# A change to a kernel

A Trainium2 kernel in raw Bass. Each change is traced through the code before it is run; then its result is given, and at the end why.

## The inputs

From the reference program:

~~~python
kernel_name = 'mk_decoder_postln_d2_seqx_r8_53abc7'
~~~

The reference program's inputs, by name, type and shape:

~~~text
x: float32 [32, 64, 256]
ctx_2048: float32 [32, 64, 256]
L0_attn_Wq: float32 [256, 256]
L0_attn_Wk: float32 [256, 256]
L0_attn_Wv: float32 [256, 256]
L0_attn_Wo: float32 [256, 256]
L0_attn_gamma: float32 [16]
L0_attn_beta: float32 [16]
L0_xattn_q_w: float32 [256, 256]
L0_xattn_q_b: float32 [256]
L0_xattn_k_w: float32 [256, 256]
L0_xattn_k_b: float32 [256]
L0_xattn_v_w: float32 [256, 256]
L0_xattn_v_b: float32 [256]
L0_xattn_k_img_w: float32 [256, 256]
L0_xattn_k_img_b: float32 [256]
L0_xattn_v_img_w: float32 [256, 256]
L0_xattn_v_img_b: float32 [256]
L0_xattn_o_w: float32 [256, 256]
L0_xattn_o_b: float32 [256]
L0_xattn_norm_q_w: float32 [256]
L0_xattn_norm_k_w: float32 [256]
L0_xattn_norm_k_img_w: float32 [256]
L0_ffn_Wg: float32 [16, 256]
L0_ffn_W1: float32 [16, 176, 256]
L0_ffn_W3: float32 [16, 176, 256]
L0_ffn_W2: float32 [16, 256, 176]
L0_ffn_Ws1: float32 [352, 256]
L0_ffn_Ws3: float32 [352, 256]
L0_ffn_Ws2: float32 [256, 352]
L1_attn_Wq: float32 [256, 256]
L1_attn_Wk: float32 [256, 64]
L1_attn_Wv: float32 [256, 64]
L1_attn_Wo: float32 [256, 256]
L1_xattn_Wq: float32 [256, 256]
L1_xattn_Wk: float32 [256, 256]
L1_xattn_Wv: float32 [256, 256]
L1_ffn_rw1: float32 [256, 128]
L1_ffn_rw2: float32 [128, 8]
L1_ffn_w1: float32 [8, 256, 1024]
L1_ffn_b1: float32 [8, 1024]
L1_ffn_w2: float32 [8, 1024, 256]
L1_ffn_b2: float32 [8, 256]
~~~

## The kernel

This version passes the check below. Parts that the changes do not touch are left out, as marked.

~~~python
import concourse.bass as bass
from concourse import mybir
from contextlib import ExitStack
import numpy as np
F32 = mybir.dt.float32
BF16 = mybir.dt.bfloat16
U32 = mybir.dt.uint32
ACT = mybir.ActivationFunctionType
ALU = mybir.AluOpType
AX = mybir.AxisListType.X
BATCH, SEQ, DIM = 32, 64, 256
TOKENS = BATCH * SEQ
P = 128
TILES = TOKENS // P
TG = 4
GROUPS = TILES // TG
# ... lines 17 to 23 left out
E1, I1, TOP1 = 8, 1024, 2
# ... lines 25 to 29 left out
    def __init__(self, sem, k=0):
        self.sem, self.k = sem, k
# ... lines 32 to 42 left out
        last = nc.tensor.matmul(dst, stills[i], movings[i], start=i == 0, stop=i == n - 1)
# ... lines 44 to 46 left out
class Count:
    primed, base = False, 0
    def __init__(self, es, nc, name, per=1, step=1):
        self.sem, self.per, self.step = es.enter_context(nc.semaphore(name)), per, step
        self.total = PAIRS * per * step
    def at(self, i, k=0):
# ... lines 53 to 64 left out
        engine = self.uses[i][1]
# ... lines 66 to 76 left out
PAIRS = TILES // 2
PTOK = 2 * P
RG = 4
def pair_tiles(p):
    return slice(2 * p, 2 * p + 2)
# ... lines 82 to 92 left out
def layer0(nc, es, io, fx):
    PJ, SB, OB = fx.PJ, fx.SB, fx.OB
    X, XTA = fx.X, fx.XT
# ... lines 96 to 142 left out
    def sem(name):
        return es.enter_context(nc.semaphore("l0_" + name))
    def count(name, per=1, step=1):
# ... lines 146 to 156 left out
    with ExitStack() as mem:
        def sb(name, shape):
            return mem.enter_context(nc.sbuf_tensor("l0_" + name, shape, F32))
# ... lines 160 to 166 left out
        XTIN, CT = sb("XTIN", [P, KC, GTOK]), sb("CT", [P, KC, GTOK])
# ... lines 168 to 176 left out
        XT = sb("XT", [P, KC, PTOK])
# ... lines 178 to 182 left out
        with nc.Block() as block:
            @block.sync
            def _(sp):
# ... lines 186 to 189 left out
                def load(g):
                    if g:
                        pj.wait_full(sp, ("la_v", g - 1, 1))
                    sp.dma_start(XTIN[:], io["xT"][:, g * GTOK:(g + 1) * GTOK].rearrange(
                        "(m p) t -> p m t", p=P)).then_inc(ld_xt.sem, 16)
                    if g:
                        pj.wait_full(sp, ("xa_v", g - 1, 1))
                    sp.dma_start(CT[:], io["cT"][:, g * GTOK:(g + 1) * GTOK].rearrange(
                        "(m p) t -> p m t", p=P)).then_inc(ld_c.sem, 16)
                    sp.dma_start(X[:, g * TG:(g + 1) * TG, :], io["x"][g * GTOK:(g + 1) * GTOK, :].rearrange(
                        "(t p) d -> p t d", p=P)).then_inc(ld_x.sem, 16)
# ... lines 201 to 215 left out
            def _(pool):
# ... lines 217 to 225 left out
                own = Steps(sem("pool_steps"))
# ... lines 227 to 351 left out
            def _(dve):
                own = Steps(sem("dve_steps"))
# ... lines 354 to 443 left out
                def softmax(j, which):
                    for r in which:
                        if r == 0:
                            dve.wait_ge(xs_full.sem, xs_full.at(j))
                        src = SB[r][:].rearrange("p (c k) -> p c k", k=SEQ)
# ... lines 449 to 686 left out
class Route:
    def __init__(self, es, nc, mem, kept, x, e, k, groups, slot_tiles):
        self.e, self.k, self.groups, self.slot_tiles = e, k, groups, slot_tiles
        sb = lambda n, shape, dt=F32: mem.enter_context(nc.sbuf_tensor(x + n, shape, dt))
        self.prob = sb("prob", [P, TILES, e])
        self.masked = sb("masked", [P, TILES, e])
# ... lines 693 to 703 stand in the diff
        self.pos, self.wt = kept
        self.past, self.own, self.low, self.lim = (sb(n, [P, e]) for n in ("past", "own", "low", "lim"))
        self.need, self.key, self.exp, self.rank, self.after = (sb(n, [P, 1]) for n in
                                                                ("need", "key", "exp", "rank", "after"))
        self.diag, self.less = sb("diag", [P, P]), sb("less", [P, P])
        self.vals, self.req, self.last = sb("vals", [P, 3, slot_tiles]), sb("req", [P, TILES]), sb("last", [P, 1])
        self.table = sb("table", [P, 3, slot_tiles], I32)
        self.tslot, self.texp, self.tneed = (self.table[:, i, :] for i in range(3))
        self.ready = sb("ready", [P, TILES], I32)
        sem = lambda n: es.enter_context(nc.semaphore(x + n))
        self.shifted, self.exped = sem("shifted"), sem("exped")
        self.counted = sem("counted")
        self.placed = sem("placed")
        self.steps = Steps(sem("steps"))
# ... lines 718 to 720 left out
    def on_pe(self, nc, pe, before, ones, rank_bank, total_bank):
        pe.wait_ge(self.steps.sem, self.hot_step)
# ... lines 723 to 725 left out
        nc.tensor.matmul(total_bank[:, 0:n], ones[:], flat, start=True, stop=True).then_inc(self.counted, 1)
    def ranks(self, do, dve, nc, value, rank, n, c1, c2, tri):
# ... lines 728 to 733 left out
        do(dve, nc.vector.tensor_reduce(rank, c1, AX, ALU.add))
    def on_dve(self, nc, dve, logits, tri, last_first, thresholds, rank_bank, total_bank, meanwhile=None):
        do, e, k, v = self.steps, self.e, self.k, nc.vector
        one = self.one[:]
# ... lines 738 to 743 stand in the diff
        do(dve, v.tensor_tensor(self.prob[:], self.prob[:], over(one, e), ALU.mult))
        value = self.prob[:]
        if self.groups:
# ... lines 747 to 753 left out
            split = lambda x: x.rearrange("p t (g j) -> p (t g) j", j=per)
# ... lines 755 to 759 left out
        index = last_first.unsqueeze(1).broadcast_to([P, TILES, e])
        for i in range(k):
            hot = self.hot[:, i]
# ... lines 763 to 771 left out
            if i < k - 1:
                do(dve, v.scalar_tensor_tensor(out=self.masked[:], in0=hot, scalar=-4.0, in1=value, op0=ALU.mult,
                                               op1=ALU.add))
                value = self.masked[:]
        self.hot_step = do.k
        if meanwhile:
# ... lines 778 to 806 stand in the diff
            do(dve, v.tensor_tensor(self.pick[:], self.hot[:, i], self.slot[:], ALU.mult))
            do(dve, v.tensor_reduce(self.posf[:, :, i], self.pick[:], AX, ALU.add))
        v.tensor_copy(self.pos[:], self.posf[:]).then_inc(self.placed, 1)
    def order_on_dve(self, nc, dve, slot_no, ident, tile_row, key_bank, table_bank, fill=None, fills=((), ())):
        do, e, v, n = self.steps, self.e, nc.vector, self.slot_tiles
# ... lines 812 to 824 stand in the diff
                                       op1=ALU.add))
        do(dve, v.scalar_tensor_tensor(out=self.key[:], in0=self.past[:, e - 1:e], scalar=float(TILES * P),
                                       in1=self.key[:], op0=ALU.mult, op1=ALU.add))
        do(dve, v.tensor_scalar(self.diag[:], ident, self.key[:, 0:1], None, ALU.mult))
# ... lines 829 to 844 left out
        v.tensor_copy(self.table[:].rearrange("p i n -> p (i n)"), table_bank[:, 0:3 * n]).then_inc(self.placed, 1)
    def order_on_pe(self, nc, pe, ones, key_bank, table_bank, between=None):
        pe.wait_ge(self.steps.sem, self.key_step)
        nc.tensor.matmul(key_bank[:, 0:P], ones[:], self.diag[:], start=True, stop=True).then_inc(self.counted, 1)
        if between:
            between()
# ... lines 851 to 864 stand in the diff
        do(dve, v.tensor_reduce(self.last[0:TILES, :], req_bank[0:TILES, 0:P], AX, ALU.max))
        do(dve, v.tensor_scalar(self.diag[0:TILES, 0:TILES], ident[0:TILES, 0:TILES], self.last[0:TILES, 0:1], None,
                                ALU.mult))
        self.ready_step = do.k
        dve.wait_ge(self.counted, 5)
        v.tensor_copy(self.ready[:], ready_bank[:, 0:TILES]).then_inc(self.placed, 1)
    def ready_on_pe(self, nc, pe, ones, ident, req_bank, ready_bank):
        pe.wait_ge(self.steps.sem, self.req_step)
        nc.tensor.transpose(req_bank[0:TILES, 0:P], self.req[:], ident[:]).then_inc(self.counted, 1)
        pe.wait_ge(self.steps.sem, self.ready_step)
# ... lines 875 to 889 stand in the diff
    return ahead is None or ahead >= k
def moe0(nc, es, io, fx):
# ... lines 892 to 895 left out
    with ExitStack() as mem:
        def sb(name, shape, dt=F32):
            return mem.enter_context(nc.sbuf_tensor("m0_" + name, shape, dt))
        def sem(name):
            return es.enter_context(nc.semaphore("m0_" + name))
# ... lines 901 to 909 left out
        BT, BH, BU, BY = fx.PJ, fx.SB[0:2], fx.SB[2:4], fx.OB
        ld_sh, ld_w, padded = sem("ld_sh"), sem("ld_w"), sem("padded")
        sh_full, sh_used, sh_h = sem("sh_full"), sem("sh_used"), sem("sh_h")
        z_full, z_used = sem("z_full"), sem("z_used")
        sent, in_place, z_added = [sem(f"sent{b}") for b in range(2)], sem("in_place"), sem("z_added")
        slots, rows_out = (x.rearrange("(s p) d -> p s d", p=P) for x in (fx.xs, fx.ys))
# ... lines 916 to 919 left out
        y_full, y_used = sem("y_full"), sem("y_used")
        stored = [sem(f"stored{b}") for b in range(2)]
        with nc.Block() as block:
            @block.sync
            def _(sp):
                for b in range(2):
                    sp.sem_inc(stored[b], 16)
# ... lines 927 to 931 left out
                for c, lo, n, e, at in ((0, 0, P, 0, 0), (1, 0, KI, 0, P), (1, KI, P - KI, 1, 0), (2, 0, HS - 2 * P, 1, P - KI)):
                    sp.dma_start(S2[lo:lo + n, c, :], io["w2"][at:at + n, E0 + e, :]).then_inc(ld_sh, 16)
# ... lines 934 to 939 left out
                def slot(j):
                    return sp.value_load(r.tslot[0:1, bass.ds(j, 1)], min_val=0, max_val=NT - 1)
                def load(j, b):
                    need, s = sp.value_load(r.tneed[0:1, bass.ds(j, 1)], min_val=1, max_val=TILES), slot(j)
                    sp.wait_ge(t_full, j + 1)
                    sp.wait_ge(in_place, need)
                    sp.dma_start(XG[:, b, :].unsqueeze(1), slots[:, bass.ds(s, 1), :]).then_inc(ld_x[b], 16)
                for j in range(7):
                    load(j, j % 4)
                def step(j, b, ahead):
                    if follows(ahead, 7):
                        load(j + 7, (b + 3) % 4)
# ... lines 952 to 955 left out
            def _(pool):
# ... lines 957 to 969 left out
                def landed(t):
                    pool.wait_ge(sent[t % 2], 16 * TOP0 * (t // 2 + 1))
                    pool.sem_inc(in_place, 1)
# ... lines 973 to 986 left out
            def _(act):
# ... lines 988 to 1020 left out
                def step(j, b, ahead):
                    if follows(ahead, 3):
                        rows(j + 3, b + 3)
                    if follows(ahead, 2):
                        silu(j + 2, b + 2)
                    if follows(ahead, 1):
                        turned_product(j + 1, b + 1)
                    store(j, b)
# ... lines 1029 to 1036 left out
            def _(dve):
# ... lines 1038 to 1059 left out
                def step(j, b, ahead):
                    if follows(ahead, 2):
                        product(j + 2, b + 2)
                    dve.wait_ge(y_full, j + 1)
                    dve.wait_ge(stored[b % 2], 8 * (j + (2 - b % 2)))
                    nc.vector.tensor_copy(Y[:, b % 2, :], BY[b % 2][:, 0:DIM]).then_inc(y_used, 1)
# ... lines 1066 to 1069 left out
            def _(pe):
# ... lines 1071 to 1120 left out
                def step(j, b, ahead):
                    if follows(ahead, 3):
                        rows(j + 3, (b + 3) % 4)
                    if follows(ahead, 2):
                        gate_up(j + 2, b + 2)
                    if follows(ahead, 1):
                        turn_product(j + 1, b + 1)
                    e = expert(j)
                    if not follows(ahead, 2):
                        pe.wait_ge(y_used, j - 1)
                    pe.wait_ge(ht_used, j + 1)
                    nc.tensor.matmul(BY[b % 2][:, 0:DIM], HT[:, b % 2, 0, :], W2A[:, bass.ds(e, 1), :],
                                     start=True, stop=False)
                    nc.tensor.matmul(BY[b % 2][:, 0:DIM], HT[:, b % 2, 1, :], W2B[:, bass.ds(e, 1), :],
                                     start=False, stop=True).then_inc(y_full, 1)
# ... lines 1136 to 1146 left out
def layer1(nc, es, io, fx):
    PJ, SB, OB, X = fx.PJ, fx.SB, fx.OB, fx.X
# ... lines 1149 to 1169 left out
    def sem(name):
        return es.enter_context(nc.semaphore("l1_" + name))
    def count(name, per=1, step=1):
# ... lines 1173 to 1185 left out
    with ExitStack() as mem:
        def sb(name, shape, dt=F32):
            return mem.enter_context(nc.sbuf_tensor("l1_" + name, shape, dt))
# ... lines 1189 to 1191 left out
        CT, GA = sb("CT", [P, KC, TOKENS]), sb("GA", [P, 2, 2, TOP0, DIM])
        par, quarter = sb("par", [P, 2]), sb("quarter", [P, 4])
        one_hot, past = sb("one_hot", [P, P], BF16), sb("past", [P, SEQ], BF16)
        XT, XTX, XTR = (sb(n, [P, KC, PTOK]) for n in ("XT", "XTX", "XTR"))
# ... lines 1196 to 1204 left out
        SS, R = sb("SS", [P, 2, 2, H32]), sb("R", [P, 2, 2, H32])
# ... lines 1206 to 1208 left out
        with nc.Block() as block:
# ... lines 1210 to 1218 left out
            def _(pool):
                own = Steps(sem("pool_steps"))
                def gather(p, t):
                    if p >= 2 and t == 0:
                        pool.wait_ge(ln_stats[0].sem, ln_stats[0].at(p - 2))
                    for k in range(TOP0):
                        pool.indirect_dma_start(
                            out=GA[:, p % 2, t, k, :], out_offset=None, in_=fx.ys,
                            in_offset=bass.IndirectOffsetOnAxis(ap=fx.pos0[:, 2 * p + t, k:k + 1], axis=0),
# ... lines 1228 to 1389 left out
            def _(dve):
                own = Steps(sem("dve_steps"))
# ... lines 1392 to 1419 left out
                def softmax(i, which):
                    dve.wait_ge(s_full.sem, s_full.at(i))
                    for r in which:
                        src = SB[r][:].rearrange("p (c k) -> p c k", k=SEQ)
# ... lines 1424 to 1427 left out
                def outputs(p, full, done, to, sums, h, d):
                    for t in range(2):
                        dve.wait_ge(full.sem, full.at(p, t))
                        got = OB[t][:, 0:h * (d + 1)].rearrange("p (n s w) -> p n s w", s=2, w=d + 1)
                        total = sums[:, t].rearrange("p (n s) -> p n s", s=2)
# ... lines 1433 to 1503 left out
            def _(pe):
# ... lines 1505 to 1669 left out
                pj.wait_emptied(pe, ("r1_h", PAIRS - 1))
                for t in range(2):
                    last = nc.tensor.matmul(pj.bank(use)[:, t * E1:(t + 1) * E1],
                                            HR[:, (TILES - 2 + t) * P:(TILES - 1 + t) * P], rw2[:], start=True, stop=True)
                last.then_inc(pj.full, 1)
def moe1(nc, es, io, fx):
# ... lines 1676 to 1682 stand in the diff
        def sem(name):
            return es.enter_context(nc.semaphore("m1_" + name))
# ... lines 1685 to 1718 stand in the diff
                for b in range(2):
                    sp.sem_inc(stored[b], 16)
                sp.wait_ge(fx.slots_zeroed1, 32)
                for dst, src in ((b1T, io["b1T"]), (eye, io["eye"])):
                    sp.dma_start(dst[:], src).then_inc(ld_s, 16)
                sp.dma_start(b2[0:E2, :], io["b2"]).then_inc(ld_s, 16)
                for e in range(E1):
                    sp.dma_start(w2[:, e], io["m1_w2"][:, e]).then_inc(ld_w2[e // 2], 16)
                def slot(j):
                    return sp.value_load(r.tslot[0:1, bass.ds(j, 1)], min_val=0, max_val=NS - 1)
                def load(j, b):
                    need, s = sp.value_load(r.tneed[0:1, bass.ds(j, 1)], min_val=1, max_val=TILES), slot(j)
                    sp.wait_ge(t_full, j + 1)
                    sp.wait_ge(in_place, need)
                    sp.dma_start(XG[:, b, :].unsqueeze(1), slots[:, bass.ds(s, 1), :]).then_inc(ld_x[b], 16)
                def load_w1(j, b, freed=None):
                    e = sp.value_load(r.texp[0:1, bass.ds(j, 1)], min_val=0, max_val=E1 - 1)
                    if freed is not None:
                        sp.wait_ge(h_gelu, freed)
                    sp.dma_start(w1[:, b].unsqueeze(2), io["m1_w1"][:, :, bass.ds(e, 1), :]).then_inc(ld_w1[b], 16)
                    sp.dma_start(b1[:, b].unsqueeze(1), io["b1T"][:, bass.ds(e, 1), :]).then_inc(ld_w1[b], 16)
# ... lines 1740 to 1780 stand in the diff
                                out=GA[:, t, k, :], out_offset=None, in_=fx.ys1,
                                in_offset=bass.IndirectOffsetOnAxis(ap=fx.pos1[:, t, k:k + 1], axis=0),
                            ).then_inc(gathered[p % AHEAD], 16)
                def norm_root(p):
                    pool.wait_ge(moments, p + 1)
                    own(pool, nc.gpsimd.tensor_scalar(rs[:, pair_tiles(p)], mv[:, pair_tiles(p), 1], EPS_LN, None, ALU.add))
                    nc.gpsimd.tensor_tensor(rs[:, pair_tiles(p)], rs[:, pair_tiles(p)],
                                            fx.neghalf[:, 0:1].broadcast_to([P, 2]), ALU.pow).then_inc(root, 1)
                def write(p):
                    pool.wait_ge(normed, p + 1)
                    pool.dma_start(io["out"][2 * p * P:2 * (p + 1) * P, :].rearrange("(t p) d -> p t d", p=P),
                                   X[:, pair_tiles(p)]).then_inc(written, 16)
                pool.wait_ge(r.placed, 3)
                for p in range(PAIRS + 2):
                    if p < PAIRS:
# ... lines 1796 to 1812 stand in the diff
                def gelu(j, b):
                    for i in range(2):
# ... lines 1815 to 1820 left out
                def step(j, b, ahead):
                    if follows(ahead, 2):
                        rows(j + 2, b)
                    if follows(ahead, 1):
                        gelu(j + 1, b + 1)
                    act.wait_ge(y_full, j + 1)
                    act.wait_ge(stored[b % 2], 8 * (j + (2 - b % 2)))
                    nc.scalar.activation(Y[:, b % 2, :], BY[b % 2][:, 0:DIM], ACT.Copy).then_inc(y_used, 1)
                rows(0, 0)
                rows(1, 1)
                gelu(0, 0)
# ... lines 1832 to 1849 stand in the diff
                    weight = r.wt[:, :, k].unsqueeze(2).broadcast_to([P, TILES, E1])
                    for lo, x, op in ((0, used[:, k].unsqueeze(1).broadcast_to([P, TILES, E1]), ALU.add),
                                      (E1, r.hot[:, k], ALU.subtract)):
                        out = AC[:, :, lo:lo + E1]
# ... lines 1854 to 1856 left out
                        do(dve, nc.vector.tensor_tensor(term[:], x, weight, ALU.mult))
                        if k == 0:
                            do(dve, nc.vector.tensor_scalar(out, term[:], -1.0, None, ALU.mult))
# ... lines 1860 to 1874 stand in the diff
                        last = nc.vector.tensor_scalar(X[:, t, :], X[:, t, :], mv[:, t, 0:1], rs[:, t:t + 1],
# ... lines 1876 to 1882 stand in the diff
                            last = nc.vector.scalar_tensor_tensor(
                                out=X[:, t, :], in0=GA[:, t, k, :], scalar=fx.wt1[:, t, k:k + 1], in1=X[:, t, :],
                                op0=ALU.mult, op1=ALU.add)
# ... lines 1886 to 1894 left out
                finish(PAIRS - 1)
            @block.tensor
            def _(pe):
# ... lines 1898 to 1936 stand in the diff
                    pe.wait_ge(ld_x[b], 4 * (j - b) + 16)
                    for m in range(KC):
                        last = nc.tensor.transpose(BT[b % 2][:, m * P:(m + 1) * P],
                                                   XG[:, b, m * P:(m + 1) * P], fx.ident[:])
                    last.then_inc(t_full, 1)
                def up(j, b):
                    pe.wait_ge(t_used, j + 1)
                    pe.wait_ge(ld_w1[b], 8 * (j - b) + 32)
                    for i in range(2):
                        pe.wait_ge(h_gelu, 2 * j + i + 1)
                        for c in range(HC):
                            for m in range(KC):
                                lo = (i * HC + c) * P
# ... lines 1950 to 1953 left out
                def step(j, b, ahead):
                    if follows(ahead, 2):
                        rows(j + 2, (b + 2) % 4)
                    if follows(ahead, 1):
                        up(j + 1, (b + 1) % 4)
                    e = expert(j)
                    for i in range(2):
                        pe.wait_ge(h_gelu, 2 * j + i + 3)
                        for c in range(i * HC, (i + 1) * HC):
# ... lines 1963 to 1975 stand in the diff
    es = ExitStack()
    with es:
        fx = Fixed()
        def sb(name, shape):
            return es.enter_context(nc.sbuf_tensor(name, shape, F32))
        banks = [es.enter_context(nc.psum_tensor(f"bank{i}", [P, 512], F32)) for i in range(8)]
        fx.PJ, fx.SB, fx.OB = banks[0:2], banks[2:6], banks[6:8]
        fx.ident, fx.ones = sb("ident", [P, P]), sb("ones", [P, P])
        fx.cmask = sb("cmask", [P, SEQ])
        fx.cneg = sb("cneg", [P, SEQ])
        fx.hm16 = sb("hm16", [P, 8])
        fx.hm8 = sb("hm8", [P, 16])
        fx.neghalf, fx.epsln, fx.epsrms = sb("neghalf", [P, 1]), sb("epsln", [P, 1]), sb("epsrms", [P, 1])
        fx.NS0 = (TOKENS * TOP0 + E0 * (P - 1)) // P
        fx.NS1 = (TOKENS * TOP1 + E1 * (P - 1)) // P
        rows = fx.NS0 * P
        fx.xs, fx.ys = (nc.dram_tensor(n, (rows, DIM), F32).ap() for n in ("xs", "ys"))
        fx.xs1, fx.ys1 = (nc.dram_tensor(n, (rows, DIM), F32).ap() for n, rows in
                          (("xs1", fx.NS1 * P), ("ys1", fx.NS1 * P)))
        fx.tri = sb("tri", [P, NGRP, NGRP])
        fx.last_first = sb("last_first", [P, E0])
        fx.before = sb("before", [P, P])
        fx.thresholds = sb("thresholds", [P, TILES])
        fx.tile_row = sb("tile_row", list(io["tile_row"].shape))
        fx.slot_no = sb("slot_no", [P, 2])
        fx.zeros = sb("zeros", [P, DIM])
        fx.slots_zeroed = es.enter_context(nc.semaphore("slots_zeroed"))
        fx.slots_zeroed1 = es.enter_context(nc.semaphore("slots_zeroed1"))
        fx.LG, fx.LG1 = sb("LG", [P, TILES, E0]), sb("LG1", [P, TILES, E1])
        (fx.pos0, fx.wt0), (fx.pos1, fx.wt1) = (
            (es.enter_context(nc.sbuf_tensor(n + "pos", [P, TILES, k], U32)), sb(n + "wt", [P, TILES, k]))
            for n, k in (("r0_", TOP0), ("r1_", TOP1)))
        fx.ready = es.enter_context(nc.semaphore("constants"))
        fx.READY = 15 * 16
        with nc.Block() as block:
            @block.scalar
            def _(act):
                for dst, src in ((fx.ident, io["ident"]), (fx.ones, io["ones"]), (fx.cmask, io["cmask"]), (fx.cneg, io["cneg"]),
# ... lines 2014 to 2016 left out
                                 (fx.thresholds, io["thresholds"]), (fx.tile_row, io["tile_row"]), (fx.zeros, io["zeros"])):
                    act.dma_start(dst[:], src).then_inc(fx.ready, 16)
        fx.X = sb("X", [P, TILES, DIM])
        with ExitStack() as turned:
            fx.XT = turned.enter_context(nc.sbuf_tensor("XT", [P, KC, TOKENS], F32))
# ... lines 2022 to 2025 left out
def layouts(a):
# ... lines 2027 to 2048 left out
    ar["last_first"] = np.tile(np.arange(E0, 0, -1, dtype=f), (P, 1))
    ar["tri"] = np.tile((e[None, :] < e[:, None]).astype(f), (P, 1, 1))
    t = np.arange(P)
    ar["before"] = (t[:, None] < t[None, :]).astype(f)
    ar["thresholds"] = np.tile(np.arange(TILES, dtype=f) * P, (P, 1))
# ... lines 2054 to 2064 left out
    w2 = np.concatenate([a["L0_ffn_W2"], a["L0_ffn_Ws2"].reshape(DIM, SHARED, I0).transpose(1, 0, 2)])
# ... lines 2066 to 2071 left out
    ar["eye"] = np.tile(np.concatenate([np.eye(E1, dtype=f)] * 2, 1), (P, 1, 1))
# ... lines 2073 to 2079 left out
    io = {}
    for name, v in arrays.items():
        io[name] = nc.dram_tensor("in_" + name, v.shape, mybir.dt.from_np(v.dtype), kind="ExternalInput").ap()
# ... lines 2083 to 2086 left out
~~~

## The check

Each version is built for the chip and then run in the instruction-level simulator with its race detector on. The run must end, and the outputs must be finite and agree with the reference within bounds. A version can fail by a data race, a semaphore race, a deadlock, NaN or inf, wrong values, a read of memory that it has not written, or a refusal by the build. The simulator fills memory that was never written with NaN and refuses most reads of bytes that still belong to an earlier tile.

## Change 1, to the kernel above

~~~diff
--- before.py
+++ after.py
@@ -693,11 +693,10 @@
         self.cmp, self.cmp2 = (sb(n, [P, TILES * max(e, groups * groups)]) for n in ("cmp", "cmp2"))
         self.sel = sb("sel", [P, TILES, e])
         self.slot = sb("slot", [P, TILES, e])
-        self.a, self.b = sb("sa", [P, TILES, e]), sb("sb", [P, TILES, e])
+        self.a, self.b = sb("sa", [P, TILES // 2 + TILES, e]), sb("sb", [P, TILES // 2 + TILES, e])
         self.one = sb("one", [P, TILES])
         self.gmax, self.grank = sb("gmax", [P, TILES, max(groups, 1)]), sb("grank", [P, TILES, max(groups, 1)])
-        self.nt, self.ends = sb("nt", [P, e]), sb("ends", [P, e])
-        self.ends2 = sb("ends2", [P, e])
+        self.nt, self.ends, self.ends2 = (sb(n, [P, e // 2 + e]) for n in ("nt", "ends", "ends2"))
         self.hot = sb("hot", [P, k, TILES, e])
         self.pick = sb("pick", [P, TILES, e])
         self.posf = sb("posf", [P, TILES, k])
@@ -738,6 +737,9 @@
         over = lambda ap, n: ap.unsqueeze(2).broadcast_to([P, TILES, n])
         do(dve, v.tensor_reduce(one, logits, AX, ALU.max))
         v.tensor_tensor(self.prob[:], logits, over(one, e), ALU.subtract).then_inc(self.shifted, 1)
+        for x, n in ((self.a, TILES // 2), (self.b, TILES // 2), (self.nt, e // 2), (self.ends, e // 2), (self.ends2, e // 2)):
+            last = v.memset(x[:, 0:n], 0.0)
+        do(dve, last)
         dve.wait_ge(self.exped, 1)
         do(dve, v.tensor_reduce(one, self.prob[:], AX, ALU.add))
         do(dve, v.reciprocal(one, one))
@@ -778,29 +780,29 @@
             meanwhile()
         dve.wait_ge(self.counted, 1)
         total = total_bank[:, 0:TILES * e].rearrange("p (t e) -> p t e", e=e)
-        do(dve, v.tensor_copy(self.a[:], total))
+        pad = TILES // 2
+        do(dve, v.tensor_copy(self.a[:, pad:], total))
         src, dst, d = self.a, self.b, 1
         while d < TILES:
-            do(dve, v.tensor_copy(dst[:, 0:d], src[:, 0:d]))
-            do(dve, v.tensor_tensor(dst[:, d:], src[:, d:], src[:, 0:TILES - d], ALU.add))
+            do(dve, v.tensor_tensor(dst[:, pad:], src[:, pad:], src[:, pad - d:pad + TILES - d], ALU.add))
             src, dst, d = dst, src, 2 * d
-        self.upto, count = src, src[:, TILES - 1, :]
+        self.upto = src[:, pad:]
+        count, slots = self.upto[:, TILES - 1, :], dst[:, pad:]
         c = self.cmp[:, 0:e * TILES].rearrange("p (e j) -> p e j", e=e)
         do(dve, v.tensor_tensor(c, count.unsqueeze(2).broadcast_to([P, e, TILES]),
                                 thresholds.unsqueeze(1).broadcast_to([P, e, TILES]), ALU.is_gt))
-        do(dve, v.tensor_reduce(self.nt[:], c, AX, ALU.add))
-        do(dve, v.tensor_tensor(dst[:], src[:], total, ALU.subtract))
-        slots = dst
+        pad = e // 2
+        do(dve, v.tensor_reduce(self.nt[:, pad:], c, AX, ALU.add))
+        do(dve, v.tensor_tensor(slots, self.upto, total, ALU.subtract))
         src, dst, d = self.nt, self.ends, 1
         while d < e:
-            do(dve, v.tensor_copy(dst[:, 0:d], src[:, 0:d]))
-            do(dve, v.tensor_tensor(dst[:, d:], src[:, d:], src[:, 0:e - d], ALU.add))
+            do(dve, v.tensor_tensor(dst[:, pad:], src[:, pad:], src[:, pad - d:pad + e - d], ALU.add))
             src, dst, d = dst, (self.ends2 if dst is self.ends else self.ends), 2 * d
-        ends, first = src, dst
+        ends, first = src[:, pad:], dst[:, pad:]
         self.end_tile, self.first_row = ends, first
-        do(dve, v.tensor_tensor(first[:], ends[:], self.nt[:], ALU.subtract))
-        do(dve, v.tensor_scalar(first[:], first[:], float(P), 0.0, ALU.mult, ALU.add))
-        do(dve, v.tensor_tensor(self.slot[:], slots[:], first[:].unsqueeze(1).broadcast_to([P, TILES, e]), ALU.add))
+        do(dve, v.tensor_tensor(first, ends, self.nt[:, pad:], ALU.subtract))
+        do(dve, v.tensor_scalar(first, first, float(P), 0.0, ALU.mult, ALU.add))
+        do(dve, v.tensor_tensor(self.slot[:], slots, first.unsqueeze(1).broadcast_to([P, TILES, e]), ALU.add))
         do(dve, v.tensor_tensor(self.slot[:], self.slot[:],
                                 rank_bank[:, 0:TILES * e].rearrange("p (t e) -> p t e", e=e), ALU.add))
         for i in range(k):
@@ -812,13 +814,13 @@
         s, row = slot_no[:, 0:1], slot_no[:, 1:2]
         upto, each = self.upto, lambda ap: ap.unsqueeze(1).broadcast_to([P, TILES, e])
         c = self.cmp[:, 0:TILES * e].rearrange("p (t e) -> p t e", e=e)
-        do(dve, v.tensor_scalar(self.past[:], self.end_tile[:], s, None, ALU.is_le))
-        do(dve, v.scalar_tensor_tensor(out=self.own[:], in0=self.first_row[:], scalar=row, in1=self.past[:],
+        do(dve, v.tensor_scalar(self.past[:], self.end_tile, s, None, ALU.is_le))
+        do(dve, v.scalar_tensor_tensor(out=self.own[:], in0=self.first_row, scalar=row, in1=self.past[:],
                                        op0=ALU.is_le, op1=ALU.subtract))
-        do(dve, v.tensor_scalar(self.low[:], self.first_row[:], row, -1.0, ALU.subtract, ALU.mult))
+        do(dve, v.tensor_scalar(self.low[:], self.first_row, row, -1.0, ALU.subtract, ALU.mult))
         do(dve, v.scalar_tensor_tensor(out=self.lim[:], in0=self.low[:], scalar=float(P), in1=upto[:, TILES - 1, :],
                                        op0=ALU.add, op1=ALU.min))
-        do(dve, v.tensor_tensor(c, upto[:], each(self.lim[:]), ALU.is_lt))
+        do(dve, v.tensor_tensor(c, upto, each(self.lim[:]), ALU.is_lt))
         do(dve, v.tensor_tensor(c, c, each(self.own[:]), ALU.mult))
         do(dve, v.tensor_reduce(self.need[:], self.cmp[:, 0:TILES * e], AX, ALU.add))
         do(dve, v.scalar_tensor_tensor(out=self.key[:], in0=self.need[:], scalar=float(P), in1=s, op0=ALU.mult,
@@ -851,14 +853,14 @@
         pe.wait_ge(self.steps.sem, self.table_step)
         nc.tensor.matmul(table_bank[:, 0:3 * self.slot_tiles], ones[:], self.vals[:].rearrange("p i n -> p (i n)"),
                          start=True, stop=True).then_inc(self.counted, 1)
-    def ready_on_dve(self, nc, dve, ident, req_bank, ready_bank):
+    def ready_on_dve(self, nc, dve, ident, req_bank, ready_bank, ahead):
         do, e, v = self.steps, self.e, nc.vector
         each = lambda ap: ap.unsqueeze(1).broadcast_to([P, TILES, e])
         c = self.cmp[:, 0:TILES * e].rearrange("p (t e) -> p t e", e=e)
-        do(dve, v.tensor_tensor(c, self.upto[:], each(self.low[:]), ALU.is_gt))
+        do(dve, v.tensor_tensor(c, self.upto, each(self.low[:]), ALU.is_gt))
         do(dve, v.tensor_tensor(c, c, each(self.own[:]), ALU.mult))
         do(dve, v.tensor_reduce(self.req[:], c, AX, ALU.add))
-        do(dve, v.tensor_scalar(self.after[:], self.rank[:], 3.0, None, ALU.add))
+        do(dve, v.tensor_scalar(self.after[:], self.rank[:], 1.0 + ahead, None, ALU.add))
         do(dve, v.tensor_scalar(self.req[:], self.req[:], self.after[:, 0:1], None, ALU.mult))
         self.req_step = do.k
         dve.wait_ge(self.counted, 4)
@@ -875,15 +877,15 @@
         nc.tensor.matmul(ready_bank[:, 0:TILES], ones[0:TILES, :], self.diag[0:TILES, 0:TILES],
                          start=True, stop=True).then_inc(self.counted, 1)
 PEEL = 7
-def tile_pipeline(engine, step, n, split=0, at_split=None):
-    if split:
-        with engine.Fori(0, split // 4) as i:
+def tile_pipeline(engine, step, n, visits=()):
+    done = 0
+    for at, visit in (*visits, (n - PEEL, None)):
+        with engine.Fori(done // 4, at // 4) as i:
             for b in range(4):
                 step(i * 4 + b, b, None)
-        at_split()
-    with engine.Fori(split // 4, (n - PEEL) // 4) as i:
-        for b in range(4):
-            step(i * 4 + b, b, None)
+        if visit:
+            visit()
+        done = at
     for j in range(n - PEEL, n):
         step(j, j % 4, n - 1 - j)
 def follows(ahead, k):
@@ -1676,7 +1678,7 @@
     NS, CH = fx.NS1, I1 // P
     E2 = 2 * E1
     HC, WB = CH // 2, 4
-    AHEAD = 2
+    AHEAD, LAG, POOL_WRITES = 2, 4, PAIRS - 2
     with ExitStack() as mem:
         def sb(name, shape):
             return mem.enter_context(nc.sbuf_tensor("m1_" + name, shape, F32))
@@ -1685,34 +1687,34 @@
         X = fx.X
         r = Route(es, nc, mem, (fx.pos1, fx.wt1), "r1_", E1, TOP1, 0, NS)
         AC, ZB, ACT_T = sb("AC", [P, TILES, E2]), sb("ZB", [P, DIM]), sb("ACT_T", [P, GROUPS, GTOK])
+        ZP = sb("ZP", [P, E1, DIM])
         w1, w2 = sb("w1", [P, WB, KC, I1]), sb("w2", [P, E1, CH, DIM])
         b1 = sb("b1", [P, WB, CH])
         b1T, b2 = sb("b1T", [P, E1, CH]), sb("b2", [P, DIM])
-        g1T, eye, GB = sb("g1T", [P, E1, CH]), sb("eye", [P, E1, E2]), sb("GB", [P, E1, CH, E2])
+        g1T, eye = sb("g1T", [P, E1, CH]), sb("eye", [P, E1, E2])
         XG, XGT = sb("XG", [P, 4, DIM]), sb("XGT", [P, 2, KC * P])
         HT, Y = sb("HT", [P, 2, CH, P]), sb("Y", [P, 2, DIM])
-        GA, R = sb("GA", [P, TILES, TOP1, DIM]), sb("R", [P, TILES, DIM])
+        GA = sb("GA", [P, TILES, TOP1, DIM])
         used, term = sb("used", [P, TOP1, E1]), sb("term", [P, TILES, E1])
         st, mv, rs = sb("st", [P, TILES, 6]), sb("mv", [P, TILES, 2]), sb("rs", [P, TILES])
         BT, BU, BH, BY = fx.PJ, fx.SB[0:2], fx.SB[2:4], fx.OB
-        turned_banks, rest_banks = BU + BT, BH + BY
         slots, rows_out = (x.rearrange("(s p) d -> p s d", p=P) for x in (fx.xs1, fx.ys1))
-        ld_s, z_done = sem("ld_s"), sem("z_done")
+        ld_s, g_full = sem("ld_s"), sem("g_full")
         ld_w1 = [sem(f"ld_w1_{b}") for b in range(WB)]
         ld_w2 = [sem(f"ld_w2_{i}") for i in range(E1 // 2)]
-        sent, in_place = [sem(f"sent{b}") for b in range(2)], sem("in_place")
+        sent, in_place = [sem(f"sent{b}") for b in range(LAG)], sem("in_place")
         ld_x = [sem(f"ld_x{b}") for b in range(4)]
-        z_gelu, z_parts, z_full = sem("z_gelu"), sem("z_parts"), sem("z_full")
-        used_full = sem("used_full")
+        used_full, side_full, side_used = sem("used_full"), sem("side_full"), sem("side_used")
         t_full, t_used = sem("t_full"), sem("t_used")
         u_full, h_gelu = sem("u_full"), sem("h_gelu")
-        y_full, y_used = sem("y_full"), sem("y_used")
+        y_full, y_used, finished = sem("y_full"), sem("y_used"), sem("finished")
         stored = [sem(f"stored{b}") for b in range(2)]
         due, gathered = sem("due"), [sem(f"gathered{i}") for i in range(AHEAD)]
-        ac_full, ac_used = sem("ac_full"), sem("ac_used")
-        rest_full, rest_used = sem("rest_full"), sem("rest_used")
         moments, root = sem("moments"), sem("root")
         normed, written = sem("normed"), sem("written")
+        SIDE = ["z"] + [("turned", g) for g in range(GROUPS)] + [("rest", p) for p in range(PAIRS)]
+        def side(what):
+            return BH[SIDE.index(what) % 2]
         with nc.Block() as block:
             @block.sync
             def _(sp):
@@ -1740,41 +1742,49 @@
                 sp.wait_ge(r.placed, 2)
                 for j in range(WB):
                     load_w1(j, j)
-                for j in range(6):
-                    load(j, j % 4)
+                    for i in ((0, 1), (2, 3), (), (4, 5))[j]:
+                        load(i, i % 4)
                 def step(j, b, ahead):
                     if follows(ahead, 6):
                         load(j + 6, (b + 2) % 4)
                     if follows(ahead, WB):
                         load_w1(j + WB, b, 2 * j + 4)
                     s = slot(j)
+                    sp.wait_ge(stored[(b + 1) % 2], 8 * j + (16 if b % 2 == 0 else 24))
+                    sp.sem_inc(finished, 1)
                     sp.wait_ge(y_used, j + 1)
                     sp.dma_start(rows_out[:, bass.ds(s, 1), :], Y[:, b % 2, :].unsqueeze(1)).then_inc(stored[b % 2], 16)
                 tile_pipeline(sp, step, NS)
                 for b in range(2):
                     sp.wait_ge(stored[b], 16 + 16 * ((NS + 1 - b) // 2))
-                sp.sem_inc(y_used, 2)
+                sp.sem_inc(finished, 1)
+                for p in range(POOL_WRITES, PAIRS):
+                    sp.wait_ge(normed, p + 1)
+                    sp.dma_start(io["out"][2 * p * P:2 * (p + 1) * P, :].rearrange("(t p) d -> p t d", p=P),
+                                 X[:, pair_tiles(p)]).then_inc(written, 16)
+                sp.wait_ge(written, 16 * PAIRS)
             @block.gpsimd
             def _(pool):
                 own = Steps(sem("pool_steps"))
                 pool.wait_ge(fx.slots_zeroed1, 32)
                 pool.wait_ge(r.placed, 1)
                 def landed(t):
-                    pool.wait_ge(sent[t % 2], 16 * TOP1 * (t // 2 + 1))
+                    pool.wait_ge(sent[t % LAG], 16 * TOP1 * (t // LAG + 1))
                     pool.sem_inc(in_place, 1)
                 for t in range(TILES):
                     for k in range(TOP1):
                         pool.indirect_dma_start(
                             out=fx.xs1, out_offset=bass.IndirectOffsetOnAxis(ap=r.pos[:, t, k:k + 1], axis=0),
-                            in_=X[:, t, :], in_offset=None).then_inc(sent[t % 2], 16)
-                    if t:
-                        landed(t - 1)
-                landed(TILES - 1)
+                            in_=X[:, t, :], in_offset=None).then_inc(sent[t % LAG], 16)
+                    if t >= LAG - 1:
+                        landed(t - LAG + 1)
+                for t in range(TILES - LAG + 1, TILES):
+                    landed(t)
                 def gather(p):
                     if p >= AHEAD:
                         pool.wait_ge(gathered[p % AHEAD], 32 * TOP1 * (p // AHEAD))
                     for t in range(2 * p, 2 * p + 2):
-                        pool.wait_ge(y_used, pool.value_load(r.ready[0:1, t:t + 1], min_val=3, max_val=NS + 2))
+                        pool.wait_ge(finished, pool.value_load(r.ready[0:1, t:t + 1], min_val=2, max_val=NS + 1))
                         pool.sem_inc(due, 1)
                         for k in range(TOP1):
                             pool.indirect_dma_start(
@@ -1796,17 +1806,13 @@
                         gather(p)
                     if 0 <= p - 1 < PAIRS:
                         norm_root(p - 1)
-                    if 0 <= p - 2:
+                    if 0 <= p - 2 < POOL_WRITES:
                         write(p - 2)
-                pool.wait_ge(written, 16 * PAIRS)
             @block.scalar
             def _(act):
                 r.on_act(nc, act)
                 act.wait_ge(ld_s, 48)
-                nc.scalar.activation(g1T[:], b1T[:], ACT.Gelu).then_inc(z_gelu, 1)
-                for g in range(GROUPS):
-                    act.wait_ge(ac_full, g + 1)
-                    nc.scalar.activation(ACT_T[0:E2, g, :], turned_banks[g][0:E2, :], ACT.Copy).then_inc(ac_used, 1)
+                nc.scalar.activation(g1T[:], b1T[:], ACT.Gelu).then_inc(g_full, 1)
                 def rows(j, b):
                     act.wait_ge(t_full, j + 5)
                     nc.scalar.activation(XGT[:, b % 2, :], BT[b % 2][:, 0:KC * P], ACT.Copy).then_inc(t_used, 1)
@@ -1832,18 +1838,13 @@
                 tile_pipeline(act, step, NS)
             @block.vector
             def _(dve):
-                def gated_units():
-                    dve.wait_ge(ld_s, 48)
-                    dve.wait_ge(z_gelu, 1)
-                    nc.vector.tensor_tensor(GB[:], g1T[:].unsqueeze(3).broadcast_to([P, E1, CH, E2]),
-                                            eye[:].unsqueeze(2).broadcast_to([P, E1, CH, E2]),
-                                            ALU.mult).then_inc(z_parts, 1)
-                r.on_dve(nc, dve, fx.LG1[:], fx.tri[:], fx.last_first[:, 0:E1], fx.thresholds[:], BH[0], BH[1], gated_units)
+                r.on_dve(nc, dve, fx.LG1[:], fx.tri[:], fx.last_first[:, 0:E1], fx.thresholds[:], BH[0], BH[1])
                 r.order_on_dve(nc, dve, fx.slot_no[:], fx.ident[:], fx.tile_row[:], BT[0], BT[1])
+                r.ready_on_dve(nc, dve, fx.ident[:], BU[0], BU[1], 1)
                 do = r.steps
                 dve.wait_ge(used_full, 1)
                 do(dve, nc.vector.tensor_reduce(
-                    used[:], BU[1][:, 0:TOP1 * TILES * E1].rearrange("p (k t e) -> p k e t", k=TOP1, t=TILES), AX,
+                    used[:], BY[0][:, 0:TOP1 * TILES * E1].rearrange("p (k t e) -> p k e t", k=TOP1, t=TILES), AX,
                     ALU.max))
                 do(dve, nc.vector.tensor_scalar(used[:], used[:], 0.0, None, ALU.is_gt))
                 for k in range(TOP1):
@@ -1860,15 +1861,31 @@
                         else:
                             do(dve, nc.vector.tensor_tensor(out, out, term[:], op))
                 r.ac_step = do.k
-                dve.wait_ge(z_full, 1)
-                nc.vector.tensor_tensor(ZB[0:E2, :], BY[1][0:E2, 0:DIM], b2[0:E2, :], ALU.add).then_inc(z_done, 1)
-                r.ready_on_dve(nc, dve, fx.ident[:], BU[0], BU[1])
+                dve.wait_ge(ld_s, 48)
+                dve.wait_ge(g_full, 1)
+                for i in range(E1 // 2):
+                    dve.wait_ge(ld_w2[i], 32)
+                for c in range(CH):
+                    for e in range(E1):
+                        if c:
+                            last = nc.vector.scalar_tensor_tensor(
+                                out=ZP[:, e, :], in0=w2[:, e, c, :], scalar=g1T[:, e, c:c + 1], in1=ZP[:, e, :],
+                                op0=ALU.mult, op1=ALU.add)
+                        else:
+                            last = nc.vector.tensor_scalar(ZP[:, e, :], w2[:, e, c, :], g1T[:, e, c:c + 1], None, ALU.mult)
+                    do(dve, last)
+                r.z_step = do.k
+                dve.wait_ge(side_full, 1)
+                nc.vector.tensor_tensor(ZB[0:E2, :], side("z")[0:E2, 0:DIM], b2[0:E2, :], ALU.add).then_inc(side_used, 1)
+                for g in range(GROUPS):
+                    dve.wait_ge(side_full, g + 2)
+                    nc.vector.tensor_copy(ACT_T[0:E2, g, :], side(("turned", g))[0:E2, :]).then_inc(side_used, 1)
+                dve.wait_ge(in_place, TILES)
                 for p in range(PAIRS):
-                    dve.wait_ge(rest_full, p + 1)
-                    nc.vector.tensor_copy(R[:, pair_tiles(p)],
-                                          rest_banks[p % 4][:].rearrange("p (t d) -> p t d", t=2)).then_inc(rest_used, 1)
-                dve.wait_ge(rest_used, PAIRS)
-                dve.wait_ge(in_place, TILES)
+                    dve.wait_ge(side_full, GROUPS + p + 2)
+                    nc.vector.tensor_tensor(X[:, pair_tiles(p)], side(("rest", p))[:].rearrange("p (t d) -> p t d", t=2),
+                                            X[:, pair_tiles(p)], ALU.add).then_inc(side_used, 1)
+                dve.wait_ge(side_used, len(SIDE))
                 def finish(p):
                     dve.wait_ge(root, p + 1)
                     for t in range(2 * p, 2 * p + 2):
@@ -1876,7 +1893,6 @@
                                                        ALU.subtract, ALU.mult)
                     last.then_inc(normed, 1)
                 for p in range(PAIRS):
-                    do(dve, nc.vector.tensor_tensor(X[:, pair_tiles(p)], R[:, pair_tiles(p)], X[:, pair_tiles(p)], ALU.add))
                     dve.wait_ge(gathered[p % AHEAD], 32 * TOP1 * (p // AHEAD + 1))
                     for k in range(TOP1):
                         for t in range(2 * p, 2 * p + 2):
@@ -1898,39 +1914,36 @@
                 pe.sem_inc(t_full, 4)
                 pe.sem_inc(h_gelu, 2)
                 r.on_pe(nc, pe, fx.before, fx.ones, BH[0], BH[1])
-                nc.tensor.matmul(BU[1][:, 0:TOP1 * TILES * E1], fx.ones[:], r.hot[:].rearrange("p k t e -> p (k t e)"),
+                nc.tensor.matmul(BY[0][:, 0:TOP1 * TILES * E1], fx.ones[:], r.hot[:].rearrange("p k t e -> p (k t e)"),
                                  start=True, stop=True).then_inc(used_full, 1)
-                pe.wait_ge(z_parts, 1)
-                def missing(experts):
-                    for e in experts:
-                        pe.wait_ge(ld_w2[e // 2], 32)
-                        for c in range(CH):
-                            last = nc.tensor.matmul(BY[1][0:E2, 0:DIM], GB[:, e, c, :], w2[:, e, c, :],
-                                                    start=e == 0 and c == 0, stop=e == E1 - 1 and c == CH - 1)
-                    return last
-                def rest(pairs):
-                    for p in pairs:
-                        if p >= 4:
-                            pe.wait_ge(rest_used, p - 3)
-                        for t in range(2):
-                            at = (2 * p + t) % TG * P
-                            last = nc.tensor.matmul(rest_banks[p % 4][:, t * DIM:(t + 1) * DIM],
-                                                    ACT_T[0:E2, p // 2, at:at + P], ZB[0:E2, :], start=True, stop=True)
-                        last.then_inc(rest_full, 1)
-                missing(range(5))
-                r.order_on_pe(nc, pe, fx.ones, BT[0], BT[1], lambda: missing(range(5, 7)))
-                missing(range(7, E1)).then_inc(z_full, 1)
-                pe.wait_ge(r.steps.sem, r.ac_step)
-                pe.wait_ge(r.placed, 2)
-                for g in range(GROUPS):
-                    for t in range(TG):
-                        last = nc.tensor.transpose(turned_banks[g][0:E2, t * P:(t + 1) * P], AC[:, g * TG + t, :],
-                                                   fx.ident[:])
-                    last.then_inc(ac_full, 1)
-                pe.wait_ge(z_done, 1)
-                pe.wait_ge(ac_used, GROUPS)
-                rest(range(4))
+                r.order_on_pe(nc, pe, fx.ones, BT[0], BT[1])
                 r.ready_on_pe(nc, pe, fx.ones, fx.ident, BU[0], BU[1])
+                def sides(lo, hi):
+                    def visit():
+                        for u in range(lo, hi):
+                            if u >= 2:
+                                pe.wait_ge(side_used, u - 1)
+                            if SIDE[u] == "z":
+                                pe.wait_ge(r.steps.sem, r.z_step)
+                                for e in range(E1):
+                                    last = nc.tensor.matmul(side("z")[0:E2, 0:DIM], eye[:, e, :], ZP[:, e, :],
+                                                            start=e == 0, stop=e == E1 - 1)
+                            elif SIDE[u][0] == "turned":
+                                g = SIDE[u][1]
+                                for t in range(TG):
+                                    last = nc.tensor.transpose(side(SIDE[u])[0:E2, t * P:(t + 1) * P],
+                                                               AC[:, g * TG + t, :], fx.ident[:])
+                            else:
+                                p = SIDE[u][1]
+                                if p % 2 == 0:
+                                    pe.wait_ge(side_used, SIDE.index(("turned", p // 2)) + 1)
+                                for t in range(2):
+                                    at = (2 * p + t) % TG * P
+                                    last = nc.tensor.matmul(side(SIDE[u])[:, t * DIM:(t + 1) * DIM],
+                                                            ACT_T[0:E2, p // 2, at:at + P], ZB[0:E2, :],
+                                                            start=True, stop=True)
+                            last.then_inc(side_full, 1)
+                    return visit
                 def expert(j):
                     return pe.value_load(r.texp[0:1, bass.ds(j, 1)], min_val=0, max_val=E1 - 1)
                 def rows(j, b):
@@ -1963,13 +1976,14 @@
                             last = nc.tensor.matmul(BY[b % 2][:, 0:DIM], HT[:, b % 2, c, :],
                                                     w2[:, bass.ds(e, 1), c, :], start=c == 0, stop=c == CH - 1)
                     last.then_inc(y_full, 1)
+                pe.wait_ge(r.placed, 2)
                 rows(0, 0)
                 rows(1, 1)
                 pe.wait_ge(r.placed, 3)
                 up(0, 0)
-                rest(range(4, PAIRS))
-                pe.wait_ge(rest_used, PAIRS)
-                tile_pipeline(pe, step, NS)
+                pe.wait_ge(r.steps.sem, r.ac_step)
+                tile_pipeline(pe, step, NS, ((8, sides(0, 2)), (12, sides(2, 4)), (16, sides(4, 6)), (20, sides(6, 8)),
+                                             (24, sides(8, 10)), (28, sides(10, 13))))
 class Fixed:
     pass
 def decoder(nc, io):
~~~

### Trace

1. The diff, hunk by hunk.
- Route buffers: `sa`, `sb`, `nt`, `ends`, `ends2` gain a front pad of TILES//2 or e//2.
- `on_dve`: memsets the pads. The two prefix scans lose their copies and read shifted into the pads.
- `order_on_dve`, `ready_on_dve`: `upto`, `end_tile`, `first_row` are now views. `after` is rank + 1 + ahead.
- `tile_pipeline`: a list of visits replaces the split.
- moe1 declarations: LAG 4, POOL_WRITES 6, `ZP` in, `GB` and `R` out, semaphores renamed, and `SIDE` on `BH`.
- sync: loads interleaved, `finished` counted, last two output writes moved here.
- gpsimd: scatter lag 4, gathers wait on `finished`.
- scalar: ACT_T copies removed.
- vector: `used` read from BY[0], `ZP` formed, side products drained, rest added straight into X.
- tensor: `missing` and `rest` removed, `sides` visits added.

2. Pads and scans. TILES = 16, pad = 8, d = 1, 2, 4, 8. The lowest read is `src[:, pad - d:...]` = 0 at d = 8, inside the zeroed rows. Four passes end with src = a and dst = b. For e = 8, pad = 4 and d = 1, 2, 4: writes go to ends, ends2, ends, and `first` is ends2. `nt` is untouched for the later subtraction. `memset(x[:, 0:n])` covers all five buffers, and `do(dve, last)` follows on a strict FIFO engine. E0 stands on a left-out line; its width is not settled here. For moe1 this closes.

3. Could the visits skip a tile? NS = (4096 + 1016)//128 = 39, so n - PEEL = 32. Fori ranges are 0-2, 2-3, 3-4, 4-5, 5-6, 6-7, 7-8, then tiles 32 to 38. All 39 are run. moe0's calls are left out.

4. Side counts. SIDE is z (0), turned 0..3 (1..4), rest 0..7 (5..12), and the visits cover 0 to 12. For u = 2, bank BH[0] waits `side_used` 1, which is z's drain. For u = 12 it waits 11, the drain of u = 10. rest 0 waits `side_used` 4 and then index 1 + 1 = 2, so ZB and ACT_T group 0 are written. DVE waits 1, then g + 2, then p + 6, ending at 13. The banks and ACT_T are ordered.

5. Does the rank/total use of BH meet side z? `z_step` comes after every `on_dve` read, and PE waits for it first. BY[0] holds `used`; PE waits `ac_step` before step 0 writes BY[0]. BT is reused after `placed` 2, BU after `placed` 3. No bank conflict appears.

6. `finished`. At step j, sp waits for `stored` of tile j - 1: j = 0 waits stored[1] 16 (the initial increment), j = 1 waits stored[0] 32, j = 2 waits stored[1] 32, j = 38 waits stored[1] 320 = 16 + 16·19. So a count of j + 1 covers tiles up to j - 1. Rank + 2 covers tile rank, and the last increment gives 40 = NS + 1, matching `max_val`. Only sp increments it.

7. Scatter lag. t = 3 issues, then landed(0) waits sent[0] 32. t = 4 reuses sent[0] only after that. t = 15 runs landed(12), and the tail handles 13, 14, 15. `in_place` reaches 16 before DVE writes X.

8. Output. The pool writes pairs 0 to 5, sp writes 6 and 7, and sp waits 128 on `written`, a total that every write must contribute to. Space: ZP adds 8 KiB per partition while GB (4 KiB) and R (16 KiB) leave, so moe1 shrinks.

9. z arithmetic. ZP[:, e] sums w2·g1T over c, one `do` per c. The matmul with `eye[:, e, :]` then sums partitions into rows e and e + 8, as GB did. DVE waits `ld_s` 48, `g_full` 1 and each `ld_w2[i]` 32, so its own reads of w2 are ordered. PE's `eye` and ZP reads follow through `z_step`.

10. Removed waits. `missing` held `pe.wait_ge(ld_w2[e // 2], 32)` for all eight experts, and ran before the pipeline. The PE step still reads w2: `w2[:, bass.ds(e, 1), c, :]` in the BY matmul. What now orders these reads after `sp.dma_start(w2[:, e], io["m1_w2"][:, e]).then_inc(ld_w2[e // 2], 16)`?

11. PE's path to step 0: `on_pe`, `used` matmul, order, ready, `placed` 2, rows(0), rows(1), `placed` 3, up(0), `ac_step`, then step 0. rows waits `ld_x`; up waits `t_used`, `ld_w1[b]` and `h_gelu`; the step's product waits `h_gelu` 2j + i + 3. None names `ld_w2`. The first PE wait that implies w2 is `r.z_step`, inside `sides(0, 2)`, reached after tiles 0 to 7.

12. Could `ac_step` carry it indirectly? DVE sets `r.ac_step = do.k` and only afterwards runs `dve.wait_ge(ld_w2[i], 32)`. `placed` 3 is earlier still. ACT's `g_full` waits `ld_s`, and the visible gelu chain depends on XGT, w1 and b1. The hidden gelu lines had no need of w2, and the hidden lines of `up` finish its w1 matmul.

13. Could queue order help? w2 is issued on sp before w1 and XG, but the Trainium skill's DMA page says DMAs through the same engine are not ordered, and completion is not FIFO per issuing engine; only the full count of a DMA's own semaphore says its data landed. Landing of `ld_w1` or `ld_x` proves nothing about `ld_w2`. Any expert chosen in tiles 0 to 7 is read unordered against its load of CH·256·4 = 8 KiB per partition.

14. Weighing. Scans, side counts, `finished` and lag all close. The w2 read by PE at step 0 has no ordering with its DMA write on any schedule, whether or not the bytes happen to land in time. The missing order exists in either case. The forecast is a data race on SBUF w2 between the load and the second product in the first eight tiles.

Verdict before the run: it fails with a data race (chance of passing: 6 in 100).

### Result

The version failed with a semaphore race.

~~~text
SemaphoreRace: SP (I-10445) increments semaphore 251:m1_written from 96 to 112 and is not ordered after Pool (I-14892)'s wait for it >= 96, which can be met by Pool (I-10899) (incremented it to 96) and also by this update: on hardware the wait may pass after either.
~~~

## Trying a fix

The message: Pool I-10899 takes `m1_written` to 96, SP I-10445 takes it from 96 to 112, and Pool I-14892 waits for 96. Before the change Pool issued all eight writes and waited for 128. Now POOL_WRITES is PAIRS - 2 = 6, so Pool's own writes make 6·16 = 96, and SP adds two writes to the same semaphore, ordered after neither Pool's wait nor Pool's last write. No printed line waits for 96; it is likely a closing wait for Pool's own DMAs. SP's increment could satisfy it while a Pool write is in flight. The repair is one semaphore per issuing engine, both awaited by SP. Separately, trace steps 10 to 13 hold: PE reads `w2` without waiting for `ld_w2`, so that wait is supplied before the pipeline.

~~~diff
--- before.py
+++ after.py
@@ -1712,5 +1712,5 @@
         due, gathered = sem("due"), [sem(f"gathered{i}") for i in range(AHEAD)]
         moments, root = sem("moments"), sem("root")
-        normed, written = sem("normed"), sem("written")
+        normed, written, written_sp = sem("normed"), sem("written"), sem("written_sp")
         SIDE = ["z"] + [("turned", g) for g in range(GROUPS)] + [("rest", p) for p in range(PAIRS)]
         def side(what):
@@ -1762,6 +1762,7 @@
                     sp.wait_ge(normed, p + 1)
                     sp.dma_start(io["out"][2 * p * P:2 * (p + 1) * P, :].rearrange("(t p) d -> p t d", p=P),
-                                 X[:, pair_tiles(p)]).then_inc(written, 16)
-                sp.wait_ge(written, 16 * PAIRS)
+                                 X[:, pair_tiles(p)]).then_inc(written_sp, 16)
+                sp.wait_ge(written, 16 * POOL_WRITES)
+                sp.wait_ge(written_sp, 16 * (PAIRS - POOL_WRITES))
             @block.gpsimd
             def _(pool):
@@ -1983,4 +1984,6 @@
                 up(0, 0)
                 pe.wait_ge(r.steps.sem, r.ac_step)
+                for i in range(E1 // 2):
+                    pe.wait_ge(ld_w2[i], 32)
                 tile_pipeline(pe, step, NS, ((8, sides(0, 2)), (12, sides(2, 4)), (16, sides(4, 6)), (20, sides(6, 8)),
                                              (24, sides(8, 10)), (28, sides(10, 13))))
~~~

Only Pool now increments `written`, to 96, and only SP increments `written_sp`, to 32; SP waits for both totals. Each `ld_w2[i]` gets exactly two increments of 16, from loads that wait for nothing PE supplies later, so the new waits cannot deadlock. One semaphore is added, while the change had a net saving of two in moe1, so the count should fit. What remains is a fault that the first message hid in a left-out line. Chance of passing: 86 in 100.

The patched version passed the check.

The run confirms the split of the counts; the patched version was not run on a chip. The closing wait was a guess beyond the printed lines. "PE reads `w2` without waiting for `ld_w2`" is true, but "trace steps 10 to 13 hold" is too strong: step 13's last claim fails where `ld_x` comes from the same DMA engines. The `ld_w2` waits hold PE until all eight experts have landed, and they may add nothing that `ld_x` does not already give. Whether restoring Pool's wait for 128 would do is untested.

## Why change 1 failed

The rule that decides the case: on a semaphore that DMAs raise, an increment that a `>=` wait did not count must be ordered after the wait, or after the increments that the wait counted. SP waits only for `normed` before each late write, and that gives neither order: five Pool writes plus one SP write also make the awaited value. The Trainium skill's DMA page warns likewise about DMAs in flight that share a semaphore.

Before the change, Pool alone incremented the semaphore and waited for its full total.

On a chip Pool's wait could pass early. SP's wait for 128 still covered every write, and no printed line reuses X afterwards, so harm is unclear (not run).

The trace in hindsight. Step 8 stopped too early. It said "sp waits 128 on `written`, a total that every write must contribute to", which is true of that wait only. It took no other wait into account and passed over two DMA issuers on one semaphore, with no order between Pool's `write` and SP's new loop.

Steps 10 to 14 made w2 the finding, and the failing run did not report it. Step 13 read the DMA page too shortly: each engine's semaphore increment lands only after every earlier write from that SDMA engine. The w2 loads precede the XG loads on SP's queue. If both use 16 engines, as their 128-partition shapes suggest, the full `ld_x` count waited for in `rows` implies that w2 landed; the DRAM layout is not printed. Step 14's "no ordering with its DMA write on any schedule" was unfounded. So was step 11's claim that `r.z_step` is the first PE wait that implies w2. The patched version waits for `ld_w2` directly, so its pass does not settle whether that wait was needed. The other recounted figures (39 tiles, 13 sides, 320, 40) hold.

To carry over. When a change moves some DMAs to a second issuing engine, give them a completion semaphore of their own, as the repair did, and check each value either engine may wait for, a closing wait for its own share included, against increments from the other: to avoid this semaphore race, each increment that the wait does not count must be ordered after the wait or after the increments that it counts. A final wait for the grand total on another engine does not by itself cover those.
